# A change to a kernel

A Trainium2 kernel in raw Bass. Each change is traced through the code before it is run; then its result is given, and at the end why.

## The inputs

From the reference program:

~~~python
kernel_name = 'mk_decoder_postln_d1_seqx_r8_bf5c67'
~~~

The reference program's inputs, by name, type and shape:

~~~text
x: float32 [8, 256, 128]
ctx_1024: float32 [8, 256, 128]
L0_attn_ln_g: float32 [128]
L0_attn_ln_b: float32 [128]
L0_attn_W_up1: float32 [256, 128]
L0_attn_conv_w: float32 [256, 1, 4]
L0_attn_conv_b: float32 [256]
L0_attn_W_ll: float32 [288, 256]
L0_attn_b_ll: float32 [288]
L0_attn_A_log: float32 [256, 16]
L0_attn_W_up2: float32 [256, 128]
L0_attn_W_down: float32 [128, 256]
L0_attn_b_down: float32 [128]
L0_xattn_ln_l_w: float32 [128]
L0_xattn_ln_l_b: float32 [128]
L0_xattn_ln_c_w: float32 [128]
L0_xattn_ln_c_b: float32 [128]
L0_xattn_Wq: float32 [128, 1024]
L0_xattn_Wkv: float32 [128, 2048]
L0_xattn_Wo: float32 [1024, 128]
L0_xattn_bo: float32 [128]
L0_ffn_Wqkv: float32 [6, 128, 3072]
L0_ffn_q_scale: float32 [6, 64]
L0_ffn_k_scale: float32 [6, 64]
L0_ffn_Wo: float32 [6, 1024, 128]
L0_ffn_ln_g: float32 [6, 128]
L0_ffn_ln_b: float32 [6, 128]
L0_ffn_W1: float32 [6, 128, 682]
L0_ffn_b1: float32 [6, 682]
L0_ffn_W2: float32 [6, 341, 128]
L0_ffn_b2: float32 [6, 128]
~~~

## The kernel

This version passes the check below. Parts that the changes do not touch are left out, as marked.

~~~python
from contextlib import ExitStack
import numpy as np
import concourse.bass as bass
from concourse import mybir
F32 = mybir.dt.float32
F32R = mybir.dt.float32r
BF16 = mybir.dt.bfloat16
ALU = mybir.AluOpType
ACT = mybir.ActivationFunctionType
AX = mybir.AxisListType
P = 128
B, L, D = 8, 256, 128
TILES = B * L // P
TPB = L // P
# ... lines 15 to 17 left out
H, DH = 16, 64
INNER = H * DH
DEPTH = 6
WIN = 32
FF = 341
SSQ_SCALE = 2.0 ** 24
def alone(eng, passed):
    eng.sem_inc(passed, 1)
def layer_norm_stats(dve, passed, act_ready, chain, rows, stats, moments):
    for j, row in enumerate(rows):
        ins = dve.bn_stats(out=stats[:, j, :], in_=row)
# ... lines 29 to 31 left out
        ins = dve.bn_aggr(out=moments[:, j, :], in_=stats[:, j, :])
# ... lines 33 to 36 left out
        self.eng, self.sem, self.base, self.per_iter, self.n = eng, sem, base, per_iter, 0
# ... lines 38 to 43 left out
def state_space_block(nc, xall, ident, eps_col, w, prefetch):
    NB = 2
    T = NB * L
# ... lines 47 to 54 left out
    with ExitStack() as ctx:
        def sb(name, shape, dt=F32):
            return ctx.enter_context(nc.sbuf_tensor(name, shape, dt))
        def sem(name):
            return ctx.enter_context(nc.semaphore(name))
# ... lines 60 to 84 left out
        xnT = sb("m_xnT", [P, T])
# ... lines 86 to 109 left out
        psD = [ctx.enter_context(nc.psum_tensor(f"m_psD{j}", [P, T], F32)) for j in range(2)]
# ... lines 111 to 113 left out
        passed = sem("m_passed")
# ... lines 115 to 124 left out
        xnT_ready = sem("m_xnT_ready")
# ... lines 126 to 147 left out
        def _(sp):
            for dst, src in [(xall[:, :, :], w["x"]), (ident[:, :], w["ident"]), (cols[:, :], w["m_cols"])]:
                sp.dma_start(dst, src).then_inc(first_loaded, 16)
            for dst, src in [(up1[:, :], w["m_up1"]),
# ... lines 152 to 155 left out
                sp.dma_start(dst, src).then_inc(loaded, 16)
# ... lines 157 to 159 left out
        def _(pool):
            with pool.Fori(0, STEPS) as i:
                for k in range(UNITS):
                    pool.wait_ge(H_ready, i * UNITS + k + 3)
                    pool.wait_ge(sum_done, i * UNITS + k + 1)
                    pool.tensor_tensor(HC[:, k % LAG, :], Hs[:, k % 2, :], Ct[:, :], ALU.mult).then_inc(HC_ready, 1)
        @block.scalar
        def _(act):
            act.preload_act_table_set(LN_EXP)
            def rsqrt_of_variance(i, n):
                act.wait_ge(mom_ready, i * 2 + n)
                act.activation(lnv[:, :], mom[:, :, 1], ACT.Ln, bias=eps_col).then_inc(act_chain, 1)
                act.wait_ge(act_chain, i * 2 + n)
                act.activation(rstd[:, :], lnv[:, :], ACT.Exp, scale=-0.5).then_inc(rstd_ready, 1)
            def scale_transposed(i):
                act.wait_ge(misc_full, i * MISC + 1)
                act.activation(xnT[:, :], psM[0][:, :], ACT.Identity, bias=ln_b, scale=ln_g).then_inc(xnT_ready, 1)
# ... lines 177 to 182 left out
            with act.Fori(0, STEPS) as i:
# ... lines 184 to 188 left out
                for c in range(NC):
                    act.wait_ge(misc_full, i * MISC + 4 + c)
                    act.activation(gate[:, c, :], psM[(3 + c) % 2][:, :], ACT.Silu).then_inc(xnT_ready, 1)
# ... lines 192 to 195 left out
                for c in range(NC):
                    act.wait_ge(misc_full, i * MISC + 6 + c)
                    act.activation(pre[:, c, :], psM[(5 + c) % 2][:, :], ACT.Identity, bias=b_del[:, c:c + 1]).then_inc(pre_ready, 1)
# ... lines 199 to 201 left out
                    act.activation(ea[:, c, :], ea[:, c, :], ACT.Exp, scale=-1.0).then_inc(ea_ready, 1)
# ... lines 203 to 205 left out
                for j, dst in enumerate((Bt, Ct)):
                    act.wait_ge(misc_full, i * MISC + 8 + j)
                    act.activation(dst[:, :], psM[(7 + j) % 2][:, :], ACT.Identity, bias=b_BC[:, j:j + 1]).then_inc(BC_ready, 1)
                for k in range(UNITS):
                    act.wait_ge(bcast_full, i * UNITS + k + 1)
                    act.wait_ge(H_ready, i * UNITS + k + 1)
                    act.activation(Ab[:, k % 2, :], psD[k % 2][:, :], ACT.Exp, scale=negA[:, k:k + 1]).then_inc(Ab_ready, 1)
# ... lines 213 to 216 left out
        def _(dve):
# ... lines 218 to 234 left out
            dve.tensor_scalar(negA[:, :], eA[:, :], -1.0, None, ALU.mult).then_inc(sel_ready, 1)
# ... lines 236 to 241 left out
            with dve.Fori(0, STEPS) as i:
# ... lines 243 to 269 left out
                def x_times_b(k):
                    s = k % 2
                    dve.wait_ge(bcast_full, i * UNITS + k + 1)
                    dve.tensor_tensor(XB[:, s, :], psX[s][:, :], Bt[:, :], ALU.mult).then_inc(XB_done, 1)
                x_times_b(0)
                for k in range(UNITS):
# ... lines 276 to 278 left out
                    dve.scalar_tensor_tensor(out=U[:, s, :], in0=Ab[:, s, :], scalar=1.0, in1=XB[:, s, :],
                                             op0=ALU.subtract, op1=ALU.mult).then_inc(U_done, 1)
# ... lines 281 to 302 left out
        def _(pe):
# ... lines 304 to 314 left out
            with pe.Fori(0, STEPS) as i:
                pe.wait_ge(xnT_ready, i * 3 + 1)
                pe.wait_ge(down_read, i + 1)
                for c in range(NC):
                    pe.matmul(psM[(1 + c) % 2][:, :], up1[:, c * P:(c + 1) * P], xnT[:, :], start=True, stop=True).then_inc(misc_full, 1)
                for c in range(NC):
                    pe.wait_ge(xpad_ready, i * NC + c + 1)
                    pe.matmul(psM[(3 + c) % 2][:, :], up2[:, c * P:(c + 1) * P], xnT[:, :], start=True, stop=True).then_inc(misc_full, 1)
                pe.wait_ge(xc_ready, i * NC + NC)
                for m in range(NC):
                    pe.wait_ge(xnT_ready, i * 3 + 2 + m)
# ... lines 326 to 358 left out
class CrossAttentionInputs:
    def __init__(self, nc, ctx, w):
        def sb(name, shape):
            return ctx.enter_context(nc.sbuf_tensor(name, shape, F32))
# ... lines 363 to 371 left out
    def load(self, sp):
        for dst, src in [(self.ctxall[:, :, :], "ctx"), (self.cols[:, :], "x_cols"), (self.wv[:, :], "x_wv"), (self.wq[:, :], "x_wq"),
                         (self.wk[:, :], "x_wk"), (self.wo[:, :, :], "x_wo"), (self.bo[:, :], "x_bo")]:
            sp.dma_start(dst, self.w[src]).then_inc(self.loaded, 16)
def cross_attention_block(nc, xall, ident, eps_col, inputs, prefetch):
    NC = INNER // P
    R = 2 * TPB
# ... lines 379 to 384 left out
    with ExitStack() as ctx:
        def sb(name, shape, dt=F32):
            return ctx.enter_context(nc.sbuf_tensor(name, shape, dt))
        def sem(name):
            return ctx.enter_context(nc.semaphore(name))
# ... lines 390 to 401 left out
        E = sb("x_E", [P, 4, TPB, L])
# ... lines 403 to 415 left out
        passed = sem("x_passed")
# ... lines 417 to 437 left out
        F_V, F_QK, F_OT, F_WO = 1, 5, 5 + NC, 5 + NC + 2 * TPB
# ... lines 439 to 442 left out
        def _(act):
# ... lines 444 to 446 left out
            def rsqrt_of_variance(i):
                act.wait_ge(mom_ready, i + 1)
                act.activation(lnv[:, :], mom[:, :, 1], ACT.Ln, bias=eps_col).then_inc(act_chain, 1)
                act.wait_ge(act_chain, max(i * 2, 1) if isinstance(i, int) else i * 2)
                act.activation(rstd[:, :], lnv[:, :], ACT.Exp, scale=-0.5).then_inc(rstd_ready, 1)
            def scale_transposed(i):
                ps, free = wait_fill(act, i, 0)
                act.activation(ctxT[:, :], ps[:, L:2 * L], ACT.Identity, bias=cols[:, 3:4], scale=cols[:, 2:3]).then_inc(catT_ready, 1)
                act.activation(latT[:, :], ps[:, 0:L], ACT.Identity, bias=cols[:, 1:2], scale=cols[:, 0:1]).then_inc(free, 1)
            rsqrt_of_variance(0)
            scale_transposed(0)
            with act.Fori(0, B) as i:
                for n in range(4):
                    ps, free = wait_fill(act, i, F_V + n)
                    act.activation(V1[:, n // 2, (n % 2) * 8:(n % 2) * 8 + 8, 0:DH],
                                   ps[:, :].rearrange("p (h d) -> p h d", d=DH), ACT.Copy).then_inc(free, 1)
                for h in range(H):
# ... lines 464 to 466 left out
                    act.activation(E[:, h % 4, :, :], psS[h % 4][:, :, :], ACT.Exp, scale=DH ** -0.5).then_inc(E_exp, 1)
                for n in range(2 * TPB):
                    ps, free = wait_fill(act, i, F_OT + n)
                    t, c0 = n % 2, (n // 2) * 4
                    act.activation(OT[:, c0:c0 + 4, t * P:(t + 1) * P], ps[:, :].rearrange("p (c q) -> p c q", c=4), ACT.Copy).then_inc(free, 1)
# ... lines 472 to 474 left out
                act.activation(lnv2[:, :], mom2[:, :, 1], ACT.Ln, bias=eps_col).then_inc(act_chain, 1)
                act.wait_ge(act_chain, i * 2 + 3)
                act.activation(rstd2[:, :], lnv2[:, :], ACT.Exp, scale=-0.5).then_inc(rstd2_ready, 1)
        @block.vector
        def _(dve):
# ... lines 480 to 485 left out
            def normalise_rows(b, n, chain):
                rows = batch_rows(xall, b) + batch_rows(ctxall, b)
# ... lines 488 to 493 left out
            with dve.Fori(0, B) as i:
# ... lines 495 to 501 left out
                def clip(h):
                    dve.wait_ge(E_exp, i * H + h + 1)
                    dve.tensor_scalar(E[:, h % 4, :, :], E[:, h % 4, :, :], LO, HI, ALU.max, ALU.min).then_inc(E_ready, 1)
# ... lines 505 to 535 left out
        def _(pe):
# ... lines 537 to 540 left out
            def transpose_rows(i):
                pe.wait_ge(hat_ready, i + 1)
                ps, full = bank(i, 0)
                for j in range(R):
                    ins = pe.transpose(ps[:, j * P:(j + 1) * P], hat[:, j, :], ident[:, :])
                ins.then_inc(full, 1)
            transpose_rows(0)
            with pe.Fori(0, B) as i:
# ... lines 549 to 551 left out
                for n in range(4):
                    ps, full = fill(F_V + n)
                    pe.matmul(ps[:, :], ctxT[:, (n // 2) * P:(n // 2 + 1) * P], wv[:, (n % 2) * 512:(n % 2 + 1) * 512],
                              start=True, stop=True).then_inc(full, 1)
                def project(c):
                    ps, full = fill(F_QK + c)
                    pe.matmul(ps[:, 0:L], wq[:, c * P:(c + 1) * P], latT[:, :], start=True, stop=True)
                    pe.matmul(ps[:, L:2 * L], wk[:, c * P:(c + 1) * P], ctxT[:, :], start=True, stop=True).then_inc(full, 1)
                def scores(c):
                    n = F_QK + c
                    pe.wait_ge(misc_free[n % 2], i * PER_BANK + n // 2 + 2)
                    for h in (2 * c, 2 * c + 1):
# ... lines 564 to 566 left out
                        for kt in range(TPB):
                            ins = pe.matmul(psS[h % 4][:, kt, :], qk[r, c % 2, 1, kt * P:(kt + 1) * P], qk[r, c % 2, 0, :], start=True, stop=True)
                        ins.then_inc(S_full, 1)
                def times_v(c):
# ... lines 571 to 574 left out
                    for j in range(2):
                        h = 2 * c + j
                        for qt in range(TPB):
                            for kt in range(TPB):
                                ins = pe.matmul(ov[:, j, qt, :], E[:, h % 4, kt, qt * P:(qt + 1) * P], V1[:, kt, h, :], start=(kt == 0), stop=(kt == TPB - 1))
                    ins.then_inc(O_full, 1)
                def transpose_out(n):
                    t, c0 = n % 2, (n // 2) * 4
                    ps, full = fill(F_OT + n)
                    for c in range(4):
                        h = 2 * (c0 + c)
                        ins = pe.transpose(ps[:, c * P:(c + 1) * P], On[:, t, h:h + 2, :].rearrange("p h d -> p (h d)"), ident[:, :])
                    ins.then_inc(full, 1)
# ... lines 588 to 602 left out
                ps, full = fill(F_WO)
                for t in range(TPB):
# ... lines 605 to 607 left out
                        ins = pe.matmul(ps[:, t * D:(t + 1) * D], OT[:, c, t * P:(t + 1) * P], wo[:, c, :], start=(c == 0), stop=(c == NC - 1))
                ins.then_inc(full, 1)
                transpose_rows(i + 1)
# ... lines 611 to 622 stand in the diff
    def __init__(self, nc, ctx, w):
        def sb(name, shape):
            return ctx.enter_context(nc.sbuf_tensor(name, shape, F32))
        self.W = sb("f_W", [P, 2, W_PAD])
        self.base_tab = sb("f_base_tab", [P, TPB, 2, 2, DH])
        self.mask32 = sb("f_mask32", [P, TPB, 3 * WIN])
        self.loaded = ctx.enter_context(nc.semaphore("f_loaded"))
        self.w_loaded = ctx.enter_context(nc.semaphore("f_w_loaded"))
        self.w = w
    def load(self, sp):
        for dst, src in [(self.base_tab[:, :, :, :, :], "f_tab"), (self.mask32[:, :, :], "f_mask")]:
            sp.dma_start(dst, self.w[src]).then_inc(self.loaded, 16)
        sp.dma_start(self.W[:, 0, 0:7 * SHARE], self.w["f_W"][:, 0, 0:7, :].rearrange("p b c -> p (b c)")).then_inc(self.w_loaded, 16)
        sp.wait_ge(self.w_loaded, 16)
        sp.dma_start(self.W[:, 0, 7 * SHARE:], self.w["f_W"][:, 0, 7, :]).then_inc(self.w_loaded, 16)
def window_layers(nc, xall, ident, eps_col, inputs, out):
    ITERS = DEPTH * B
    CH = INNER // P
    KEYS = 3 * WIN
# ... lines 642 to 647 stand in the diff
        def sem(name):
            return ctx.enter_context(nc.semaphore(name))
        def ps(name, shape):
            return ctx.enter_context(nc.psum_tensor(name, shape, F32))
# ... lines 652 to 655 left out
        maskb = sb("f_maskb", [P, TPB, GH // 2, KEYS], BF16)
# ... lines 657 to 660 left out
        qkraw = sb("f_qkraw", [P, 2 * INNER])
        m12 = sb("f_m12", [P, 2, 2, INNER])
        sq = sb("f_sq", [P, 2 * INNER])
# ... lines 664 to 667 left out
        qkr = sb("f_qkr", [P, 2 * INNER])
        Vt = sb("f_Vt", [P, 2, INNER])
        V96 = sb("f_V96", [KEYS, 2, 2, INNER])
# ... lines 671 to 673 left out
        Pr = sb("f_Pr", [P, 2, GH, KEYS])
        den = sb("f_den", [P, 2, GH])
        rden = sb("f_rden", [P, 2, GH])
# ... lines 677 to 694 stand in the diff
        fin_r = sb("f_fin_r", [P, TILES])
        psA = [ps(f"f_psA{j}", [P, 512]) for j in range(2)]
        psD = [ps(f"f_psD{j}", [P, 512]) for j in range(2)]
# ... lines 698 to 701 left out
        passed = sem("f_passed")
# ... lines 703 to 709 left out
        xT_ready = sem("f_xT_ready")
# ... lines 711 to 733 left out
        x1_ready = sem("f_x1_ready")
        x1b_ready = sem("f_x1b_ready")
        dve_chain = sem("f_dve_chain")
# ... lines 737 to 749 stand in the diff
        fin_mom = sem("f_fin_mom")
        fin_rstd = sem("f_fin_rstd")
        fin_done = sem("f_fin_done")
        fin_chain = sem("f_fin_chain")
        stored = sem("f_stored")
        block = ctx.enter_context(nc.Block())
        def slots(eng, slot):
# ... lines 757 to 776 stand in the diff
                return W[:, s, col:col + n]
            s = (i_of_layer // B) % 2
            return W[:, bass.ds(s, 1), col:col + n].rearrange("p a c -> p (a c)")
        def tile_of(i, t):
# ... lines 781 to 786 stand in the diff
            return max(5, (last_col - 1) // SHARE)
        @block.sync
        def _(sp):
            sp.wait_ge(setup, 1)
            def shift_in(i, t):
                a = i * 2 + t
                sp.wait_ge(x2_done, a + 1)
                alone(sp, passed)
                at_least(sp, A_free[9], a - 1)
                src = tile_of(i, t)
                sp.dma_start(xsA[:, t, 0:64], src[:, 0:64]).then_inc(xsA_ready[t], 16)
# ... lines 798 to 803 stand in the diff
                if "C" in stages:
                    sp.wait_ge(x1_ready, i * 2 + (t - 1))
                    sp.dma_start(xsC[:, t, 0:64], x1[:, t, 0:64]).then_inc(xsC_ready[t], 16)
# ... lines 807 to 812 stand in the diff
                    at_least(sp, O_free[1], u - 1)
                    sp.dma_start(V96[WIN:KEYS, t, 0, :], Vt[0:HQ, t, :]).then_inc(V96_ready[t], 16)
                    sp.dma_start(V96[:, t, 1, :], Vt[WIN:P, t, :]).then_inc(V96_ready[t], 16)
                    if t == 1:
                        sp.dma_start(V96[0:WIN, 1, 0, :], Vt[P - WIN:P, 0, :]).then_inc(V96_ready[t], 16)
                if "A" in stages and t == 1 and not is_first(i):
                    share = i - 1
                    nxt = share // B + 1
                    dst = W[:, :, :].rearrange("p s (b c) -> p (s b) c", b=B)[:, bass.ds((nxt % 2) * B + share % B, 1), :]
                    src = w["f_W"].rearrange("p l b c -> p (l b) c")[:, bass.ds((share + B) % (DEPTH * B), 1), :]
                    sp.wait_ge(x2_done, share * 2 + 16)
# ... lines 824 to 831 stand in the diff
            sp.dma_start(out, xall[:, :, :]).then_inc(stored, 16)
            sp.wait_ge(stored, 16)
        @block.gpsimd
        def _(pool):
            pool.wait_ge(setup, 1)
            def normalise_probs(v, g):
                pool.wait_ge(rden_ready[g], v + 1)
                for j in range(2):
                    pv = Pr[:, g, :, :].rearrange("p (a c) k -> p a c k", a=2)[:, :, 2 * j:2 * j + 2, :]
                    rv = rden[:, g, :].rearrange("p (a c) -> p a c", a=2)[:, :, 2 * j:2 * j + 2]
                    pool.tensor_tensor(pv, pv, rv.unsqueeze(3).broadcast_to([P, 2, 2, KEYS]), ALU.mult).then_inc(Pr_ready[g][j], 1)
            def rotate(u, j):
                pool.wait_ge(m12_done[j], u + 1)
                mv = m12[:, j, :, :].rearrange("p m (h two d) -> p m h two d", two=2, d=DH // 2)
                pool.tensor_tensor(mv[:, 0], mv[:, 0], mv[:, 1, :, ::-1, :], ALU.add).then_inc(rot_done[j], 1)
            def scale(u, j):
                pool.wait_ge(rot_done[j], u + 1)
                pool.wait_ge(rn_ready, u + 1)
                pool.tensor_tensor(qkr[:, j * INNER:(j + 1) * INNER].rearrange("p (h d) -> p h d", d=DH),
# ... lines 851 to 857 stand in the diff
                    alone(pool, passed)
                    sc = weights(i, W_SCALE, 2 * DH).rearrange("p (a d) -> p a d", a=2).unsqueeze(2).broadcast_to([P, 2, 2, DH])
# ... lines 860 to 878 stand in the diff
                    if "B" in stages:
                        pool.wait_ge(A_full[7], v + 1)
                    scale(u, 0)
                    scale(u, 1)
            slots(pool, slot)
        @block.scalar
        def _(act):
            act.preload_act_table_set(LN_EXP)
            act.wait_ge(setup, 1)
            act.activation(x0[:, :, :], xall[:, :, :], ACT.Copy).then_inc(act_chain, 1)
            def evacuate_tokens(u, t):
                act.wait_ge(xT_full, u + 1)
# ... lines 891 to 898 stand in the diff
                    act.activation(PT[:, j, :, :], psP[0:KEYS, :, :], ACT.Copy).then_inc(P_free[g][j], 1)
                def evacuate_v(j):
                    act.wait_ge(A_full[8 + j], u + 1)
# ... lines 902 to 905 left out
                    act.activation(Vt[:, t, j * 512:(j + 1) * 512], psA[j][:, :], ACT.Copy).then_inc(A_free[8 + j], 1)
                def evacuate_out(g):
                    act.wait_ge(O_full[g], (v, wu)[g] + 1)
                    act.activation(oT[:, (q, t)[g], 4 * g:4 * g + 4, :], psO[:, :, :], ACT.Copy).then_inc(O_free[g], 1)
# ... lines 910 to 912 left out
                def evacuate_raw(n):
                    if n == 0:
                        at_least(act, m12_done[1], u)
                    act.wait_ge(A_full[n], u + 1)
                    act.activation(qkraw[:, n * 512:(n + 1) * 512], psA[n % 2][:, :], ACT.Copy).then_inc(A_free[n], 1)
                def evacuate_qk(n):
                    act.wait_ge(A_full[4 + n], v + 1)
                    c0 = (n // 2) * 4
                    src = psA[n % 2][:, :].rearrange("p (c q) -> p c q", c=4)
                    dst = kT[:, q, c0:c0 + 4, WIN:WIN + P] if n % 2 else qT[:, q, c0:c0 + 4, :]
                    act.activation(dst, src, ACT.Copy).then_inc(A_free[4 + n], 1)
                if "A" in stages:
                    evacuate_raw(0)
                    evacuate_raw(1)
# ... lines 927 to 936 stand in the diff
                    evacuate_probs(1, 1)
                if "A" in stages:
                    evacuate_raw(3)
                if "B" in stages:
                    if q == 1:
                        act.activation(kT[:, 1, :, 0:WIN], kT[:, 0, :, P:P + WIN], ACT.Copy).then_inc(kprev_ready, 1)
# ... lines 943 to 948 left out
                    evacuate_qk(3)
                if "A" in stages:
# ... lines 951 to 958 stand in the diff
                if "A" in stages:
                    evacuate_v(0)
                if "A" in stages:
# ... lines 962 to 971 stand in the diff
                    exponentials(1)
                    evacuate_probs(0, 1)
                if "A" in stages:
                    act.wait_ge(ssq_ready, u + 1)
                    act.activation(lnq[:, :], ssq[:, :], ACT.Ln, bias=consts[:, 0:1], scale=SSQ_SCALE).then_inc(lnq_done, 1)
                    act.wait_ge(lnq_done, u + 1)
                    act.activation(rn0[:, :], lnq[:, :], ACT.Exp, bias=consts[:, 1:2], scale=-0.5).then_inc(rn0_ready, 1)
                if "C" in stages:
                    act.wait_ge(momC_ready, wu + 1)
                    act.activation(lnC[:, :], momC[:, 1:2], ACT.Ln, bias=eps_col).then_inc(act_chain, 1)
                    act.wait_ge(act_chain, wu + 2)
                    act.activation(rstdC[:, :], lnC[:, :], ACT.Exp, scale=-0.5).then_inc(rstdC_ready, 1)
# ... lines 984 to 986 left out
            slots(act, slot)
            act.wait_ge(fin_mom, 1)
            act.activation(fin_ln[:, :], fin_m[:, :, 1], ACT.Ln, bias=eps_col).then_inc(fin_chain, 1)
            act.wait_ge(fin_chain, 2)
            act.activation(fin_r[:, :], fin_ln[:, :], ACT.Exp, scale=-0.5).then_inc(fin_rstd, 1)
        @block.vector
        def _(dve):
# ... lines 994 to 998 left out
            dve.memset(consts[:, 1:2], 0.5 * float(np.log(SSQ_SCALE)))
            dve.wait_ge(loaded, 32)
            dve.tensor_copy(identb[:, :], ident[:, :])
            dve.tensor_copy(maskb[:, :, :, :], mask32[:, :, :].unsqueeze(2).broadcast_to([P, TPB, GH // 2, KEYS])).then_inc(setup, 1)
            dve.sem_inc(x2_done, 16)
            def less_maximum(v, g):
# ... lines 1005 to 1007 left out
                at_least(dve, P_free[g][1], v)
                mb = mx[:, g, :].rearrange("p (a c) -> p a c", a=2).unsqueeze(3).broadcast_to([P, 2, GH // 2, KEYS])
                dve.tensor_tensor(Pr[:, g, :, :].rearrange("p (a c) k -> p a c k", a=2), S4, mb, ALU.subtract).then_inc(S_free[g], 1)
            def denominators(v, g):
                dve.wait_ge(exp_done[g], v + 1)
                dve.tensor_reduce(den[:, g, :], Pr[:, g, :, :], axis=AX.X, op=ALU.add).then_inc(den_done[g], 1)
# ... lines 1014 to 1024 stand in the diff
                        dve.wait_ge(qkr_ready[1], u)
                    for j in range(2):
                        dve.wait_ge(A_free[2 * j + 1], u + 1)
                        rv = qkraw[:, j * INNER:(j + 1) * INNER].rearrange("p (h d) -> p h d", d=DH)
# ... lines 1029 to 1044 stand in the diff
                if "A" in stages:
                    dve.wait_ge(sq_ready, u + 1)
                    dve.tensor_reduce(ssq[:, :], sq[:, :].rearrange("p (h d) -> p h d", d=DH), axis=AX.X, op=ALU.add).then_inc(ssq_ready, 1)
                if "C" in stages:
                    dve.wait_ge(xsC_ready[t], i * (32, 48)[t])
                    dve.bn_stats(out=statC[:, :], in_=xsC[:, t, :]).then_inc(dve_chain, 1)
                    dve.wait_ge(dve_chain, wu + 1)
                    alone(dve, passed)
# ... lines 1053 to 1055 left out
                if "A" in stages:
                    dve.wait_ge(rn0_ready, u + 1)
                    dve.tensor_scalar(rn[:, 0:H], rn0[:, 0:H], 1e12, 8.0, ALU.min, ALU.mult)
# ... lines 1059 to 1069 stand in the diff
            dve.tensor_tensor(x0[:, :, :], x0[:, :, :], xall[:, :, :], ALU.add).then_inc(fin_chain, 1)
            dve.wait_ge(fin_chain, 1)
            for j in range(TILES):
                ins = dve.bn_stats(out=fin_s[:, j, :], in_=x0[:, j, :])
            ins.then_inc(dve_chain, 1)
            dve.wait_ge(dve_chain, ITERS * 2 + 1)
# ... lines 1076 to 1079 left out
            for j in range(TILES):
                ins = dve.tensor_scalar(xall[:, j, :], x0[:, j, :], fin_m[:, j, 0:1], fin_r[:, j:j + 1], ALU.subtract, ALU.mult)
            ins.then_inc(fin_done, 1)
        @block.tensor
        def _(pe):
            pe.wait_ge(setup, 1)
            def transpose_tokens(u, i, t):
                pe.wait_ge(xsA_ready[t], (i + 1) * (32, 48)[t])
# ... lines 1088 to 1095 stand in the diff
                    elif n >= 8 and "B" not in stages:
                        pe.wait_ge(A_free[n - 6], u + 1)
                    elif n in (4, 5) and "A" not in stages:
# ... lines 1099 to 1105 left out
                def scores(g):
                    if g == 0:
                        at_least(pe, S_free[1], v)
# ... lines 1109 to 1120 left out
                def transpose_probs(g, j):
                    unit = (v, wu)[g]
# ... lines 1123 to 1125 left out
                    for n in range(4):
                        h = 4 * j + n
                        ins = pe.transpose(psP[0:KEYS, n, :], Pr[:, g, (h % 2) * 4 + h // 2, :], ident[:, :])
                    ins.then_inc(P_full[g][j], 1)
                def times_v(g, j):
                    unit, tile = ((v, q), (wu, t))[g]
# ... lines 1132 to 1135 left out
                    elif "C" in stages:
                        pe.wait_ge(x1_ready, wu + 1)
# ... lines 1138 to 1148 left out
                def transpose_qk(n):
                    free_bank(4 + n)
                    p = psA[n % 2]
                    for c in range(4):
                        col = (n % 2) * INNER + ((n // 2) * 4 + c) * P
                        ins = pe.transpose(p[:, c * P:(c + 1) * P], qkr[:, col:col + P], ident[:, :])
                    ins.then_inc(A_full[4 + n], 1)
                def project(n):
                    n_fill = (0, 1, 2, 3, 8, 9)[n]
                    free_bank(n_fill)
                    pe.matmul(psA[n % 2][:, :], xT[:, t, :], weights(i, W_QKV + n * 512, 512), start=True, stop=True).then_inc(A_full[n_fill], 1)
                if "A" in stages:
                    pe.wait_ge(xT_ready, u + 1)
                    weights_here(pe, i, share_of(W_SCALE))
# ... lines 1163 to 1171 stand in the diff
                    project(2)
                if "C" in stages:
                    transpose_probs(1, 1)
                if "A" in stages:
                    project(3)
# ... lines 1177 to 1197 stand in the diff
                    if q == 1:
                        pe.wait_ge(kprev_ready, i)
                    scores(0)
                if "A" in stages:
                    project(4)
                if "C" in stages:
                    pe.wait_ge(O_free[1], wu + 1)
                    for c in range(CH):
                        ins = pe.matmul(psO[:, 0, :], oT[:, t, c, :], weights(i - 1, W_O + c * D, D), start=(c == 0), stop=(c == CH - 1))
                    ins.then_inc(wo_full, 1)
                if "B" in stages:
                    scores(1)
                if "A" in stages:
# ... lines 1211 to 1238 stand in the diff
            transpose_tokens(0, 0, 0)
            slots(pe, slot)
def host_layout(x):
    f = np.float32
    up = lambda a: np.ascontiguousarray(a, dtype=f)
    w = {}
    w["x"] = up(x["x"].reshape(TILES, P, D).transpose(1, 0, 2))
    w["ident"] = np.eye(P, dtype=f)
# ... lines 1247 to 1253 left out
    w["m_wB"] = kc(np.tile(W[DI:DI + NST], (G, 1)))
    w["m_wC"] = kc(np.tile(W[DI + NST:], (G, 1)))
    b = x["L0_attn_b_ll"]
    w["m_cols"] = up(np.concatenate([
        x["L0_attn_ln_g"][:, None], x["L0_attn_ln_b"][:, None], x["L0_attn_conv_b"].reshape(2, P).T,
        b[:DI].reshape(2, P).T, np.tile(b[DI:DI + NST], G)[:, None], np.tile(b[DI + NST:], G)[:, None],
        x["L0_attn_conv_w"].reshape(2, P, 4).transpose(1, 0, 2).reshape(P, 8)], axis=1))
    w["m_alog"] = up(x["L0_attn_A_log"].reshape(DI // G, P).T)
    w["m_bdown"] = up(np.broadcast_to(x["L0_attn_b_down"], (P, D)))
    col = np.arange(NST * P)
    w["m_sel"] = up(col[None, :] // NST == np.arange(P)[:, None])
    w["m_pick"] = up(np.arange(P)[None, None, :] == (np.arange(P)[:, None, None] // NST + G * np.arange(P // G)[None, :, None]))
    w["ctx"] = up(x["ctx_1024"].reshape(TILES, P, D).transpose(1, 0, 2))
    w["x_cols"] = up(np.stack([x["L0_xattn_ln_l_w"], x["L0_xattn_ln_l_b"], x["L0_xattn_ln_c_w"], x["L0_xattn_ln_c_b"]], axis=1))
    w["x_wq"] = up(x["L0_xattn_Wq"])
    w["x_wk"] = up(x["L0_xattn_Wkv"][:, :INNER])
    w["x_wv"] = up(x["L0_xattn_Wkv"][:, INNER:])
    w["x_wo"] = up(x["L0_xattn_Wo"].reshape(INNER // P, P, D).transpose(1, 0, 2))
    w["x_bo"] = up(np.broadcast_to(x["L0_xattn_bo"], (P, D)))
    pack = np.zeros((P, DEPTH, W_PAD), f)
    rows = lambda a: np.broadcast_to(a, (P,) + a.shape)
    for l in range(DEPTH):
        put = lambda col, a: pack[:a.shape[0], l, col:col + a.shape[1]].__setitem__(slice(None), a)
        put(W_QKV, x["L0_ffn_Wqkv"][l])
        put(W_SCALE, rows(x["L0_ffn_q_scale"][l]))
        put(W_SCALE + DH, rows(x["L0_ffn_k_scale"][l]))
# ... lines 1280 to 1291 stand in the diff
    freqs = t[:, None] * inv_freq[None, :]
    base = (half + f(0.4 * DH)) / f(1.4 * DH)
    scale = base[None, :] ** ((t - L // 2) / f(WIN // 2))[:, None]
    two = lambda a: np.concatenate([a, a], -1)
    cos, sin, scale = two(np.cos(freqs)), np.concatenate([np.sin(freqs), -np.sin(freqs)], -1), two(scale)
    tab = np.stack([np.stack([cos * s, sin * s]) for s in (scale, f(1.0) / scale)])
    w["f_tab"] = up(tab.reshape(2, 2, TPB, P, DH).transpose(3, 2, 0, 1, 4))
    it = np.arange(L)
    key = (it // (P // 2) * (P // 2) - WIN)[:, None] + np.arange(3 * WIN)[None, :]
    seen = (key <= it[:, None]) & (key >= it[:, None] - WIN) & (key >= 0)
    w["f_mask"] = up(np.where(seen, 0.0, -1e30).reshape(TPB, P, 3 * WIN).transpose(1, 0, 2))
    return w
def decoder_layer(nc, w, out):
    with ExitStack() as ctx:
        xall = ctx.enter_context(nc.sbuf_tensor("xall", [P, TILES, D], F32))
        ident = ctx.enter_context(nc.sbuf_tensor("ident", [P, P], F32))
# ... lines 1308 to 1316 left out
        with ExitStack() as window_ctx:
            window = WindowInputs(nc, window_ctx, w)
            with ExitStack() as cross_ctx:
                cross = CrossAttentionInputs(nc, cross_ctx, w)
                state_space_block(nc, xall, ident, eps[:, :], w, cross.load)
                cross_attention_block(nc, xall, ident, eps[:, :], cross, window.load)
            window_layers(nc, xall, ident, eps[:, :], window, out)
def kernel(**inputs):
# ... lines 1325 to 1327 left out
    arrays = host_layout({k: np.asarray(v) for k, v in inputs.items()})
# ... lines 1329 to 1332 left out
    return np.asarray(r.results[0]["out_x"]).transpose(1, 0, 2).reshape(B, L, D)
~~~

## The check

Each version is built for the chip and then run in the instruction-level simulator with its race detector on. The run must end, and the outputs must be finite and agree with the reference within bounds. A version can fail by a data race, a semaphore race, a deadlock, NaN or inf, wrong values, a read of memory that it has not written, or a refusal by the build. The simulator fills memory that was never written with NaN and refuses most reads of bytes that still belong to an earlier tile.

## Change 1, to the kernel above

~~~diff
--- before.py
+++ after.py
@@ -611,12 +611,11 @@
 W_QKV = 0
 W_SCALE = W_QKV + 3 * INNER
 W_LN = W_SCALE + 2 * DH
-W_O = W_LN + 2
-W_1 = W_O + INNER // P * D
-W_B1 = W_1 + 2 * FF
-W_2 = W_B1 + 2 * FF
-W_B2 = W_2 + 3 * D
-W_COLS = W_B2 + D
+W_B2 = W_LN + 2
+W_O = W_B2 + D
+W_2 = W_O + INNER // P * D
+W_COLS = W_2 + 3 * D
+W1_COLS = 2 * FF + 6
 SHARE = -(-W_COLS // B)
 W_PAD = SHARE * B
 class WindowInputs:
@@ -642,6 +641,8 @@
     HQ = P // 2
     A_FILLS = 10
     GH = H // 2
+    FC = [min(P, FF - c * P) for c in range(3)]
+    T2 = TPB * P
     with ExitStack() as ctx:
         def sb(name, shape, dt=F32):
             return ctx.enter_context(nc.sbuf_tensor(name, shape, dt))
@@ -677,18 +678,16 @@
         PT = sb("f_PT", [KEYS, 2, 4, P])
         oT = sb("f_oT", [P, 2, CH, P])
         x1 = sb("f_x1", [P, 2, D])
-        x1b = sb("f_x1b", [P, 2, D])
         xsC = sb("f_xsC", [P, 2, D])
         statC = sb("f_statC", [P, 6])
         momC = sb("f_momC", [P, 2])
         lnC = sb("f_lnC", [P, 1])
         rstdC = sb("f_rstdC", [P, 1])
         hatC = sb("f_hatC", [P, 2, D])
-        xnT = sb("f_xnT", [P, P])
-        ga = sb("f_ga", [P, 2, FF])
-        ge = sb("f_ge", [P, FF])
-        hh = sb("f_hh", [P, FF])
-        hT = sb("f_hT", [P, 3, P])
+        W1 = sb("f_W1", [P, W1_COLS])
+        xnT = sb("f_xnT", [P, T2])
+        ge = sb("f_ge", [P, 3, T2])
+        hT = sb("f_hT", [P, 3, T2])
         fin_s = sb("f_fin_s", [P, TILES, 6])
         fin_m = sb("f_fin_m", [P, TILES, 2])
         fin_ln = sb("f_fin_ln", [P, TILES])
@@ -737,13 +736,12 @@
         momC_ready = sem("f_momC_ready")
         rstdC_ready = sem("f_rstdC_ready")
         hatC_ready = sem("f_hatC_ready")
+        w1_loaded = sem("f_w1_loaded")
         xn_full = sem("f_xn_full")
         xnT_ready = sem("f_xnT_ready")
-        ga_full = [sem("f_a_full"), sem("f_gate_full")]
-        ga_ready = [sem("f_a_ready"), sem("f_gate_ready")]
+        gate_full = [sem(f"f_gate_full{j}") for j in range(2)]
+        a_full = [sem(f"f_a_full{j}") for j in range(2)]
         ge_ready = sem("f_ge_ready")
-        hh_ready = sem("f_hh_ready")
-        hT_full = sem("f_hT_full")
         hT_ready = sem("f_hT_ready")
         w2_full = sem("f_w2_full")
         x2_done = sem("f_x2_done")
@@ -757,20 +755,23 @@
             slot(0, 0, "A")
             slot(0, 1, "AB")
             slot(1, 0, "ABC")
-            slot(1, 1, "ABCD")
+            slot(1, 1, "ABC")
             with eng.Fori(2, ITERS) as i:
                 slot(i, 0, "ABCD")
-                slot(i, 1, "ABCD")
+                slot(i, 1, "ABCE")
             slot(ITERS, 0, "BCD")
-            slot(ITERS, 1, "CD")
+            slot(ITERS, 1, "CE")
             slot(ITERS + 1, 0, "D")
+            slot(ITERS + 1, 1, "E")
         def is_first(i):
             return isinstance(i, int) and i == 0
         def at_least(eng, s, n):
             if not (isinstance(n, int) and n <= 0):
                 eng.wait_ge(s, n)
-        def unit_d(i, t):
-            return (i - 2, 1) if t == 0 else (i - 1, 0)
+        def bias_col(n):
+            return W1[:, 2 * FF + n:2 * FF + n + 1]
+        def bank_of(c):
+            return (psD[1][:, c * T2:(c + 1) * T2], 0) if c < 2 else (psD[0][:, T2:2 * T2], 1)
         def weights(i_of_layer, col, n):
             if isinstance(i_of_layer, int):
                 s = i_of_layer // B % 2
@@ -781,6 +782,10 @@
             if isinstance(i, int):
                 return xall[:, i % B * TPB + t, :]
             return xall[:, bass.ds((i % B) * TPB + t, 1), :].rearrange("p a d -> p (a d)")
+        def tiles_of(i):
+            if isinstance(i, int):
+                return xall[:, i % B * TPB:i % B * TPB + TPB, :]
+            return xall[:, bass.ds((i % B) * TPB, TPB), :]
         def weights_here(eng, k, last_share):
             eng.wait_ge(w_loaded, max(k + last_share - 5, 1) * 16 if isinstance(k, int) else (k + last_share - 5) * 16)
         def share_of(last_col):
@@ -798,6 +803,12 @@
                 sp.dma_start(xsA[1:P, t, 64:D], src[0:P - 1, 64:D]).then_inc(xsA_ready[t], 16)
                 if t == 1:
                     sp.dma_start(xsA[0:1, 1, 64:D], tile_of(i, 0)[P - 1:P, 64:D]).then_inc(xsA_ready[t], 16)
+            def load_up_projection(i):
+                if isinstance(i, int):
+                    src = w["f_W1"][:, i // B, :]
+                else:
+                    src = w["f_W1"][:, bass.ds(i // B, 1), :].rearrange("p a c -> p (a c)")
+                sp.dma_start(W1[:, :], src).then_inc(w1_loaded, 16)
             def slot(i, t, stages):
                 if "A" in stages:
                     shift_in(i + t, 1 - t)
@@ -807,6 +818,9 @@
                     sp.dma_start(xsC[1:P, t, 64:D], x1[0:P - 1, t, 64:D]).then_inc(xsC_ready[t], 16)
                     if t == 1:
                         sp.dma_start(xsC[0:1, 1, 64:D], x1[P - 1:P, 0, 64:D]).then_inc(xsC_ready[t], 16)
+                if "E" in stages and not (isinstance(i, int) and i > ITERS):
+                    sp.wait_ge(hT_ready, (i - 1) * 3)
+                    load_up_projection(i - 1)
                 if "A" in stages:
                     u = i * 2 + t
                     sp.wait_ge(A_free[9], u + 1)
@@ -824,8 +838,10 @@
                     alone(sp, passed)
                     sp.wait_ge(w_loaded, (share + 2) * 16)
                     sp.dma_start(dst, src).then_inc(w_loaded, 16)
+            load_up_projection(0)
             shift_in(0, 0)
             slots(sp, slot)
+            sp.wait_ge(w1_loaded, ITERS * 16)
             sp.wait_ge(w_loaded, (ITERS + 1) * 16)
             sp.wait_ge(xsA_ready[0], (ITERS + 1) * 32)
             sp.wait_ge(fin_done, 1)
@@ -851,7 +867,7 @@
                                    m12[:, j, 0, :].rearrange("p (h d) -> p h d", d=DH),
                                    rn[:, j * H:(j + 1) * H].unsqueeze(2).broadcast_to([P, H, DH]), ALU.mult).then_inc(qkr_ready[j], 1)
             def slot(i, t, stages):
-                u, v, wu, du = i * 2 + t, i * 2 + (t - 1), i * 2 + (t - 2), i * 2 + (t - 3)
+                u, v, wu = i * 2 + t, i * 2 + (t - 1), i * 2 + (t - 2)
                 if "A" in stages:
                     weights_here(pool, i, share_of(W_LN))
                     at_least(pool, m12_done[0], u)
@@ -860,19 +876,13 @@
                     pool.tensor_tensor(tab[:, t, :, :, :], base_tab[:, t, :, :, :], sc, ALU.mult).then_inc(tab_ready, 1)
                     rotate(u, 0)
                     rotate(u, 1)
-                if "D" in stages:
-                    pool.wait_ge(x2_done, du + 16)
-                    pool.wait_ge(ge_ready, du + 1)
-                    pool.wait_ge(ga_ready[0], du + 1)
-                    pool.tensor_tensor(hh[:, :], ga[:, 0, :], ge[:, :], ALU.mult).then_inc(hh_ready, 1)
                 if "B" in stages:
                     normalise_probs(v, 0)
                 if "C" in stages:
-                    weights_here(pool, i - 1, share_of(W_COLS))
+                    weights_here(pool, i - 1, share_of(W_O))
                     pool.wait_ge(x1_ready, wu + 1)
-                    pool.wait_ge(x2_done, wu + 15)
                     alone(pool, passed)
-                    pool.tensor_tensor(x1b[:, t, :], x1[:, t, :], weights(i - 1, W_B2, D), ALU.add).then_inc(x1b_ready, 1)
+                    pool.tensor_tensor(tile_of(i - 1, t), x1[:, t, :], weights(i - 1, W_B2, D), ALU.add).then_inc(x1b_ready, 1)
                 if "B" in stages:
                     normalise_probs(v, 1)
                 if "A" in stages:
@@ -891,8 +901,7 @@
                 act.activation(xT[:, t, :], psD[0][:, 0:P], ACT.Copy).then_inc(xT_ready, 1)
             def slot(i, t, stages):
                 q = 1 - t
-                u, v, wu, du = i * 2 + t, i * 2 + (t - 1), i * 2 + (t - 2), i * 2 + (t - 3)
-                di, dt = unit_d(i, t)
+                u, v, wu = i * 2 + t, i * 2 + (t - 1), i * 2 + (t - 2)
                 def evacuate_probs(g, j):
                     unit = (v, wu)[g]
                     act.wait_ge(P_full[g][j], unit + 1)
@@ -927,10 +936,10 @@
                 if "C" in stages:
                     evacuate_probs(1, 0)
                 if "D" in stages:
-                    act.wait_ge(xn_full, du + 1)
-                    weights_here(act, di, share_of(W_O))
+                    act.wait_ge(xn_full, i - 1)
+                    weights_here(act, i - 2, share_of(W_O))
                     alone(act, passed)
-                    act.activation(xnT[:, :], psD[0][:, 0:P], ACT.Identity, bias=weights(di, W_LN + 1, 1), scale=weights(di, W_LN, 1)).then_inc(xnT_ready, 1)
+                    act.activation(xnT[:, :], psD[0][:, 0:T2], ACT.Identity, bias=weights(i - 2, W_LN + 1, 1), scale=weights(i - 2, W_LN, 1)).then_inc(xnT_ready, 1)
                 if "A" in stages:
                     evacuate_raw(2)
                 if "C" in stages:
@@ -951,8 +960,12 @@
                     act.wait_ge(A_free[3], u + 1)
                     act.activation(sq[:, :], qkraw[:, :], ACT.Square).then_inc(sq_ready, 1)
                 if "D" in stages:
-                    act.wait_ge(ga_ready[1], du + 1)
-                    act.activation(ge[:, :], ga[:, 1, :], ACT.Gelu).then_inc(ge_ready, 1)
+                    at_least(act, hT_ready, (i - 2) * 3)
+                    for c in range(3):
+                        src, j = bank_of(c)
+                        if c != 1:
+                            act.wait_ge(gate_full[j], i - 1)
+                        act.activation(ge[0:FC[c], c, :], src[0:FC[c], :], ACT.Gelu, bias=bias_col(3 + c)[0:FC[c], :]).then_inc(ge_ready, 1)
                     act.preload_act_table_set(LN_EXP)
                 if "B" in stages:
                     exponentials(0)
@@ -962,10 +975,6 @@
                     evacuate_v(1)
                 if "B" in stages:
                     evacuate_probs(0, 0)
-                if "D" in stages:
-                    act.wait_ge(hT_full, du + 1)
-                    act.activation(hT[:, 0:2, :], psD[1][:, 0:2 * P].rearrange("p (c q) -> p c q", c=2), ACT.Copy)
-                    act.activation(hT[0:FF - 2 * P, 2, :], psD[1][0:FF - 2 * P, 2 * P:3 * P], ACT.Copy).then_inc(hT_ready, 1)
                 if "A" in stages:
                     evacuate_tokens(u + 1, 1 - t)
                 if "B" in stages:
@@ -1014,11 +1023,13 @@
                 dve.wait_ge(den_done[g], v + 1)
                 dve.reciprocal(rden[:, g, :], den[:, g, :]).then_inc(rden_ready[g], 1)
             def slot(i, t, stages):
-                u, v, wu, du = i * 2 + t, i * 2 + (t - 1), i * 2 + (t - 2), i * 2 + (t - 3)
-                di, dt = unit_d(i, t)
-                def add_bias(n):
-                    dve.wait_ge(ga_full[n], du + 1)
-                    dve.tensor_tensor(ga[:, n, :], psD[n][:, 0:FF], weights(di, W_B1 + n * FF, FF), ALU.add).then_inc(ga_ready[n], 1)
+                u, v, wu = i * 2 + t, i * 2 + (t - 1), i * 2 + (t - 2)
+                def gated(c):
+                    src, j = bank_of(c)
+                    if c != 1:
+                        dve.wait_ge(a_full[j], i - 1)
+                    dve.scalar_tensor_tensor(out=hT[0:FC[c], c, :], in0=src[0:FC[c], :], scalar=bias_col(c)[0:FC[c], :],
+                                             in1=ge[0:FC[c], c, :], op0=ALU.add, op1=ALU.mult).then_inc(hT_ready, 1)
                 if "A" in stages:
                     dve.wait_ge(tab_ready, u + 1)
                     if "B" in stages:
@@ -1029,16 +1040,19 @@
                         dve.tensor_tensor(m12[:, j, :, :].rearrange("p m (h d) -> p m h d", d=DH),
                                           rv.unsqueeze(1).broadcast_to([P, 2, H, DH]),
                                           tab[:, t, j, :, :].unsqueeze(2).broadcast_to([P, 2, H, DH]), ALU.mult).then_inc(m12_done[j], 1)
-                if "D" in stages:
-                    weights_here(dve, di, share_of(W_2))
-                    add_bias(1)
-                    add_bias(0)
+                if "E" in stages:
+                    dve.wait_ge(ge_ready, (i - 1) * 3)
+                    gated(0)
+                    gated(1)
+                    gated(2)
                 if "B" in stages:
                     less_maximum(v, 0)
                 if "B" in stages:
                     denominators(v, 0)
                 if "C" in stages:
                     dve.wait_ge(wo_full, wu + 1)
+                    at_least(dve, x1b_ready, wu - 1)
+                    alone(dve, passed)
                     dve.tensor_tensor(x1[:, t, :], psO[:, 0, :], tile_of(i - 1, t), ALU.add).then_inc(x1_ready, 1)
                 if "B" in stages:
                     less_maximum(v, 1)
@@ -1059,11 +1073,13 @@
                     dve.tensor_scalar(rn[:, H:2 * H], rn0[:, H:2 * H], 1e12, None, ALU.min).then_inc(rn_ready, 1)
                 if "C" in stages:
                     dve.wait_ge(rstdC_ready, wu + 1)
+                    at_least(dve, xn_full, i - 1)
                     dve.tensor_scalar(hatC[:, t, :], xsC[:, t, :], momC[:, 0:1], rstdC[:, :], ALU.subtract, ALU.mult).then_inc(hatC_ready, 1)
-                if "D" in stages:
-                    dve.wait_ge(w2_full, du + 1)
-                    dve.wait_ge(x1b_ready, du + 1)
-                    dve.tensor_tensor(tile_of(di, dt), psD[0][:, 0:D], x1b[:, dt, :], ALU.add).then_inc(x2_done, 1)
+                if "E" in stages:
+                    dve.wait_ge(w2_full, i - 1)
+                    dve.wait_ge(x1b_ready, (i - 1) * 2)
+                    alone(dve, passed)
+                    dve.tensor_tensor(tiles_of(i - 2), psD[0][:, T2:2 * T2].rearrange("p (t d) -> p t d", d=D), tiles_of(i - 2), ALU.add).then_inc(x2_done, 2)
             slots(dve, slot)
             dve.wait_ge(act_chain, 1)
             dve.wait_ge(x2_done, ITERS * 2 + 16)
@@ -1088,8 +1104,7 @@
                 pe.transpose(psD[0][:, 0:P], xsA[:, t, :], ident[:, :]).then_inc(xT_full, 1)
             def slot(i, t, stages):
                 q = 1 - t
-                u, v, wu, du = i * 2 + t, i * 2 + (t - 1), i * 2 + (t - 2), i * 2 + (t - 3)
-                di, dt = unit_d(i, t)
+                u, v, wu = i * 2 + t, i * 2 + (t - 1), i * 2 + (t - 2)
                 def free_bank(n):
                     if n < 2:
                         at_least(pe, A_free[n + 8], u)
@@ -1163,9 +1178,13 @@
                     project(0)
                     project(1)
                 if "D" in stages:
-                    pe.wait_ge(hatC_ready, du + 1)
-                    pe.wait_ge(x2_done, du + 16)
-                    pe.transpose(psD[0][:, 0:P], hatC[:, dt, :], ident[:, :]).then_inc(xn_full, 1)
+                    pe.wait_ge(hatC_ready, (i - 1) * 2)
+                    pe.wait_ge(x2_done, (i - 2) * 2 + 16)
+                    if "A" not in stages:
+                        pe.wait_ge(xT_ready, ITERS * 2 + 1)
+                    for tt in range(TPB):
+                        ins = pe.transpose(psD[0][:, tt * P:(tt + 1) * P], hatC[:, tt, :], ident[:, :])
+                    ins.then_inc(xn_full, 1)
                 if "C" in stages:
                     transpose_probs(1, 0)
                 if "A" in stages:
@@ -1177,21 +1196,31 @@
                 if "C" in stages:
                     times_v(1, 0)
                     times_v(1, 1)
-                def w1(n):
-                    pe.matmul(psD[n][:, 0:FF], xnT[:, :], weights(di, W_1 + n * FF, FF), start=True, stop=True).then_inc(ga_full[n], 1)
+                def w1(n, c, full):
+                    ins = pe.matmul(bank_of(c)[0][0:FC[c], :], W1[:, n * FF + c * P:n * FF + c * P + FC[c]], xnT[:, :], start=True, stop=True)
+                    if c > 0:
+                        ins.then_inc(full[bank_of(c)[1]], 1)
                 if "B" in stages:
                     pe.wait_ge(qkr_ready[1], v + 1)
                     transpose_qk(0)
                     transpose_qk(1)
                 if "D" in stages:
-                    weights_here(pe, di, share_of(W_B1))
-                    pe.wait_ge(xnT_ready, du + 1)
-                    w1(1)
+                    pe.wait_ge(w1_loaded, (i - 1) * 16)
+                    pe.wait_ge(xnT_ready, i - 1)
+                    w1(1, 0, gate_full)
+                    w1(1, 1, gate_full)
+                if "E" in stages:
+                    pe.wait_ge(ge_ready, (i - 2) * 3 + 2)
+                    w1(0, 0, a_full)
+                    w1(0, 1, a_full)
                 if "B" in stages:
                     transpose_qk(2)
                     transpose_qk(3)
                 if "D" in stages:
-                    w1(0)
+                    w1(1, 2, gate_full)
+                if "E" in stages:
+                    pe.wait_ge(ge_ready, (i - 1) * 3)
+                    w1(0, 2, a_full)
                 if "B" in stages:
                     pe.wait_ge(A_free[6], v + 1)
                     pe.wait_ge(A_free[7], v + 1)
@@ -1211,28 +1240,22 @@
                     project(5)
                 if "B" in stages:
                     transpose_probs(0, 0)
-                if "D" in stages:
-                    pe.wait_ge(hh_ready, du + 1)
-                    p = psD[1]
-                    for c in range(3):
-                        n = min(P, FF - c * P)
-                        ins = pe.transpose(p[0:n, c * P:(c + 1) * P], hh[:, c * P:c * P + n], ident[:, :])
-                    ins.then_inc(hT_full, 1)
                 if "A" in stages:
                     transpose_tokens(u + 1, i + t, 1 - t)
                 if "B" in stages:
                     transpose_probs(0, 1)
                 if "B" in stages:
                     times_v(0, 0)
-                if "D" in stages:
-                    weights_here(pe, di, share_of(W_B2))
-                    pe.wait_ge(hT_ready, du + 1)
+                if "E" in stages:
+                    weights_here(pe, i - 2, share_of(W_COLS))
+                    pe.wait_ge(hT_ready, (i - 1) * 3)
                     if "A" in stages:
                         pe.wait_ge(xT_ready, u + 2)
                     p = psD[0]
-                    for c in range(3):
-                        n = min(P, FF - c * P)
-                        ins = pe.matmul(p[:, 0:D], hT[0:n, c, :], weights(di, W_2 + c * D, D)[0:n, :], start=(c == 0), stop=(c == 2))
+                    for tt in range(TPB):
+                        for c in range(3):
+                            ins = pe.matmul(p[:, T2 + tt * D:T2 + (tt + 1) * D], hT[0:FC[c], c, tt * P:(tt + 1) * P],
+                                            weights(i - 2, W_2 + c * D, D)[0:FC[c], :], start=(c == 0), stop=(c == 2))
                     ins.then_inc(w2_full, 1)
                 if "B" in stages:
                     times_v(0, 1)
@@ -1280,12 +1303,18 @@
         put(W_LN, x["L0_ffn_ln_g"][l][:, None])
         put(W_LN + 1, x["L0_ffn_ln_b"][l][:, None])
         put(W_O, x["L0_ffn_Wo"][l].reshape(INNER // P, P, D).transpose(1, 0, 2).reshape(P, -1))
-        put(W_1, x["L0_ffn_W1"][l])
-        put(W_B1, rows(x["L0_ffn_b1"][l]))
         for c in range(3):
             put(W_2 + c * D, x["L0_ffn_W2"][l][c * P:(c + 1) * P])
         put(W_B2, rows(x["L0_ffn_b2"][l]))
     w["f_W"] = pack.reshape(P, DEPTH, B, SHARE)
+    up_proj = np.zeros((P, DEPTH, W1_COLS), f)
+    for l in range(DEPTH):
+        up_proj[:, l, 0:2 * FF] = x["L0_ffn_W1"][l]
+        for n in range(2):
+            for c in range(3):
+                m = min(P, FF - c * P)
+                up_proj[0:m, l, 2 * FF + 3 * n + c] = x["L0_ffn_b1"][l][n * FF + c * P:n * FF + c * P + m]
+    w["f_W1"] = up_proj
     half = np.arange(0, DH, 2, dtype=f)
     inv_freq = f(1.0) / f(10000.0) ** (half / f(DH))
     t = np.arange(L, dtype=f)
~~~

### Trace

1. The diff in order.
 - Layout: W_B2 moves before W_O; W_1 and W_B1 leave the pack; W1_COLS = 688.
 - Buffers: x1b, ga and hh go; W1, a wider xnT, ge and hT [P,3,256] come.
 - Semaphores: w1_loaded, gate_full[2] and a_full[2] come.
 - slots: stage D at t=0 (both tiles), stage E at t=1. bank_of: c=0,1 are the halves of psD[1], c=2 is the upper half of psD[0].
 - sync: load_up_projection. Pool: x1+b2 goes into xall. ACT: xnT, three Gelus. DVE: gated, x2 over two tiles. PE: two transposes, w1 matmuls, w2 into psD[0] upper half.
 - Host: f_W1.

2. Layout numbers. W_QKV 0, W_SCALE 3072, W_LN 3200, W_B2 3202, W_O 3330, W_2 = 3330+1024 = 4354, W_COLS = 4738. SHARE = ceil(4738/8) = 593, W_PAD 4744. share_of(W_O) covers last column 3329: 3329//593 = 5, so 5. share_of(W_COLS): 4737//593 = 7. share_of(W_SCALE): 3071//593 = 5. Shares 0 to 6 load first, then share 7. Does W_O at stage C use shares beyond 5? It spans columns to 4353, share 7; the wait before it in PE lies in left-out or old lines that name no new constant. On PE the old w1 wait on share_of(W_B1) is gone. Pool waits weights_here(i-1, 5), which is for its own read.

3. Stage C's W_O matmul on PE, at slot (i,0) reads layer (i-1)//B. PE's wait at A is weights_here(i, 5): w_loaded >= i*16, with a floor of 16. Need for W_O in iteration k=i-1: share 7, that is (k+2)*16 = (i+1)*16. In the old layout W_O ran 3202 to 4225 and SHARE was ceil(6102/8) = 763, so share 5 sufficed ((4225)//763 = 5). So a new wait is needed: (i+1)*16. What supplies it? The printed C block shows only `pe.wait_ge(O_free[1], wu + 1)` before the matmul.

4. Which DMA brings share 7 of a layer? For share index s = i-1, nxt = s//B+1 and `share % B` is the slot: it writes layer nxt's share at iteration i = s+1, t=1. Layer 1's share 7 has s = 7, issued in slot (8,1) after x2_done >= 7*2+16 = 30 and w_loaded >= 9*16; it then makes w_loaded 10*16. Layer 1 begins at k = 8. weights_here(k=8, 7) = (8+7-5)*16 = 160, agreeing. W_O with k=8 is read in slots (9,0) and (9,1). At (9,0), PE's A wait is weights_here(9,5) = 144, below 160. So could W_O run before share 7 lands?

5. Other edges into that matmul at (9,0). x1 is later. Stage A on PE at (9,0) needs xT_ready 19, from xsA for unit 18, shifted in by sync at slot (8,1) via shift_in(9,0), which comes before the share DMA in that slot. Share 7's DMA is issued last in slot (8,1), after A_free[9] for u=17, V96 DMAs, and x2_done >= 30. Is x2_done 30 ordered before (9,0)'s matmul? x2_done 16+2n after n pairs; 30 means pair of i-2 = 6 done, at slot (8,1) E. The DMA issue and that E end together, and the transfer may land after. At (9,0), PE D wait x2_done >= (9-2)*2+16 = 30 precedes C. So E of 8 is done, but the DMA's landing is not implied.

6. Does a Pool edge help? Pool in (9,0) C waits weights_here(8,5) = 128; no. ACT's D at (9,0): weights_here(7,5) = 112; no. PE's E at (8,1): weights_here(6,7) = 128; at (9,1): weights_here(7,7) = 144. Pool's A at (9,0): 144. Sync, later in its queue, at slot (9,0): shift_in(9,1), then xsC needing x1_ready; these are issued after the DMA, but issue is not landing. The Trainium skill's DMA page says only the full completion count shows the data landed. So nothing printed in the changed lines orders share 7 with W_O's columns from 7*593 = 4151 to 4353, chunks c = 6 (4098–4225) and c = 7 (4226–4353). Chunk c = 6 and 7 read share 7.

7. Is share 7 of layer 1 in fact the last needed? At (9,0) share 6 (s=6, issued in slot (7,1), count 9*16=144) is met by PE's 144. Only share 7 is exposed. The left-out PE lines might hold a weights_here; `times_v` lines 1138 to 1148 are hidden, and belong to helper bodies. In the old layout, share_of(W_1) would be max(5, 4225//763=5) = 5, so no share beyond 5 was needed, and PE's A wait weights_here(i,5) covered k = i-1 with a step to spare. A hidden wait there had no cause.

8. Layer 0 for contrast: shares 0–6 first and share 7 with a second +16; loads happen in the earlier block's prefetch. Slot (1,0) C is k=0: A's wait gives max(1,1)*16 = 16, while 32 is needed. The same gap there, though timing is generous.

9. PSUM. xT transposes go to psD[0][:,0:128], xn to psD[0][:,0:256], a/gate c=2 and w2 to the upper half. `evacuate_tokens` reads psD[0] on ACT while PE writes w1(1,2)? At (i,0): PE order is xn, gate 0/1, gate 2, tokens. ACT writes xnT (PE waits xnT_ready), then Gelu c=2 waits gate_full[1]; the token transpose on PE follows in (i,0) without an own wait on ge_ready: is Gelu's read of psD[0] concurrent with PE's transpose write to the same bank? PE at `transpose_tokens` has one printed wait, on xsA_ready. The exponentials come after Gelu on ACT: `transpose_probs(0, 0)` needs Pr_ready, hence exp_done after Gelu in ACT's order. With B present that closes it.

10. E at (i,1): w1(0,2) waits ge_ready (i-1)*3, then DVE gated(2) reads psD[0]; PE's token transpose comes after transpose_probs(0,0), whose probabilities follow DVE less_maximum(v,0), after gated(2). Closed. w2 waits hT_ready and xT_ready u+2. DVE reads x2; at (i+1,0) PE waits x2_done. a c=0 overwrites gate c=0 after ge_ready +2: both gelus of psD[1] done. gate at next D: psD[1] read by gated 0/1, ordered through x2_done. W1 reload waits hT_ready (i-1)*3: all w1 done. ge rewrite waits hT_ready. Closed.

11. xall: Pool writes x1+b2 at (i,t) for tile i-1, with x1_ready after xall was read by DVE. Shift reads of that tile (xsA) precede by chains; the next shift waits x2_done a+1, with 16 offset and +2 steps. a = 2i+t ≤ x2_done−1: for i=8, a=17 needs 18, pair 0 done. Even and odd both met. x1 rewrite waits x1b_ready wu-1 and the sync xsC reads are behind xsC_ready waits. hatC rewrite waits xn_full i-1: at (i,0), i-1 pairs transposed (D of i). At i=1: at_least with 0 skips. At (1,1), also 0. Closed.

12. Build: scalar_tensor_tensor takes a PSUM in0 and SBUF in1, one PSUM input, all at partition 0. psD halves hold 256 fp32 each, one bank of 512. At (ITERS+1, 1) "E" waits ge_ready ITERS*3, w1_loaded ITERS*16; sync loads ITERS in all. The deadlock check: PE (i,1) E waits ge_ready (i-2)*3+2, filled in D of (i,0). Clear. Slot (1,1) has lost D, and the first E is i=2, waiting hT_ready (1)*3 on sync before xsC-later work; sync's V96 for slot (2,1) follows that wait, and hT needs only earlier work plus probabilities? PE's w1(0,2) precedes B's scores there, DVE gated precedes less_maximum. No cycle.

13. Weighing. The firmest fault is the W_O read in PE's stage C against the share-7 DMA: no printed semaphore wait orders them, and it is a write/read of W with no edge. The race detector goes by ordering, not timing, so lucky landing would not help. The hidden PE lines are the remaining doubt. The forecast is a data race on W.

Verdict before the run: it fails with a data race (chance of passing: 24 in 100).

### Result

The version failed with a data race.

~~~text
RaceCondition: Single-core race (core 0)
READ(f_W) without proper synchronization with prior op WRITE(f_W) that updates f_w_loaded to 160, but this READ only waited on f_w_loaded >= 144. The prior op is SDMA packets on HWDGE queue of SP (qSPDynamicHW) engines 0,1,2,3,4,5,6,7,8,9,10,11,12,13,14,15 (#171 on engine 0).
Prior Instruction I-2574 :  SP DMACopy out=[dt.float32@f_W_set:R[SP_tmp_2564][[9488, 128], [1, 593]], R64[SP_bcreg0_lo:SP_bcreg0_hi]] in=[dt.float32@in_f_W_set:R[SP_tmp_2572][[28464, 128], [1, 593]], R64[SP_bcreg0_lo:SP_bcreg0_hi]] queue=qSPDynamicHW mode=Copy oob_is_err=True cce_op=AluOpType.bypass single_packet=False ant_dge_precooked=True  update:S[f_w_loaded]+=16
Current Instruction I-4208 :  PE Matmult out=[dt.float32@f_psO_set:[[512, 128], [1, 128]]] in=[dt.float32@f_W_set:R[PE_tmp_4206][[9488, 128], [1, 128]], dt.float32@f_oT_set+768:[[2048, 128], [1, 128]]] start_tensor_calc=False stop_tensor_calc=False tile_size=(128, 128) tile_position=(0, 0) 
~~~

## Trying a fix

Steps 3 to 6 found this fault. I-4208 is the PE stage C matmul of `W_O`, covered only by f_w_loaded >= 144. I-2574, on the SP queue, brings the share that ends at 160. PE must wait for (i + 1) * 16 there, because `W_O` now reaches column 4353, in share 7.

~~~diff
--- before.py
+++ after.py
@@ -1231,4 +1231,5 @@
                     project(4)
                 if "C" in stages:
+                    weights_here(pe, i - 1, share_of(W_2))
                     pe.wait_ge(O_free[1], wu + 1)
                     for c in range(CH):
~~~

`share_of(W_2)` is 4353 // 593 = 7, so the wait is (i + 1) * 16: 32 at i = 1, 160 at i = 9 and 784 at `ITERS`, exactly the total loaded. That transfer is issued in slot (i - 1, 1) once `x2_done` reaches 2 * i + 12, which stage E of that slot supplies, so no cycle appears. The other printed readers of `W` wait far enough. A hidden fault in later layers or the tail slots is the remaining risk, and a modest one. Chance of passing: 85 in 100.

The patched version passed the check.

The run confirms the cure; the patched version was not run on a chip. The wait stands before chunk 0 although chunks 0 to 5 end at column 4097, in share 6, so it gives up their overlap with share 7's landing. The forecast's "which stage E of that slot supplies" holds from i = 3: at i = 2 `dve.sem_inc(x2_done, 16)` supplies the 16, and at i = 1 the load of layer 0 gives 32.

## Why change 1 failed

The deciding rule comes from the message, backed by the Trainium skill's DMA page: only the full completion count shows that data landed. Before the change `W_O` ended at column 4225 and `SHARE` was 763, so share 5 sufficed, and PE's stage A wait for i×16 covered it. A chip is exposed to stale weights too, since nothing orders the DMA's landing before the read.

The trace in hindsight. The forecast of a data race on `W` was right. Steps 2 to 6 decided it.

Step 8 says "The same gap there" for layer 0. Its arithmetic holds (16 waited, 32 needed), but the message names only layer 1's share, and what left-out lines of the earlier block or its end add is not printed. PE runs slot (1,0) before slot (9,0), and the detector stopped the run only at the later one, so the run does not bear that gap out; the repair's wait gives 32 there.

Step 7 rested on left-out PE lines holding no sufficient wait; the result settles that. Step 9 also leaned on partly hidden waits. The patched version leaves the PSUM, `xall` and `W1` orders of steps 9 to 11 and the slots of step 12 as they are, and it passed. Step 12 slips in one detail: the wait for `w1_loaded` at ITERS×16 stands in PE's stage D of slot (ITERS+1, 0) and at the end of sync, not in stage E.

To carry over. When a packed weight buffer that arrives in shares is laid out anew, recompute for every reader the last share it touches under the new share size, the readers outside the diff included, and compare it with the count that reader has waited for.
